# A change to a kernel

A Trainium2 kernel in raw Bass. Each change is traced through the code before it is run; then its result is given, and at the end why.

## The inputs

The reference program's inputs, by name, type and shape:

~~~text
L0_attn_u: float32 [4, 1024, 256]
L0_attn_Wq: float32 [256, 256]
L0_attn_bq: float32 [256]
L0_attn_Wk: float32 [256, 256]
L0_attn_bk: float32 [256]
L0_attn_Wv: float32 [256, 256]
L0_attn_bv: float32 [256]
L0_attn_ssm_k_kernel: float32 [256, 512]
L0_attn_ssm_k_D: float32 [256]
L0_attn_ssm_kernel: float32 [32, 512]
L0_attn_D: float32 [32]
L0_attn_Wo: float32 [256, 256]
L0_attn_bo: float32 [256]
L0_ffn_Wr: float32 [256, 8]
L0_ffn_W1: float32 [8, 256, 1024]
L0_ffn_W2: float32 [8, 1024, 256]
L0_c: float32 [4, 256]
L0_wmod: float32 [256, 1536]
~~~

## The kernel

This version passes the check below. Parts that the changes do not touch are left out, as marked.

~~~python
from contextlib import ExitStack, contextmanager
import numpy as np
import concourse.bass as bass
from concourse import mybir
ALU = mybir.AluOpType
ACT = mybir.ActivationFunctionType
AX = mybir.AxisListType
F32 = mybir.dt.float32
I32 = mybir.dt.int32
U32 = mybir.dt.uint32
F32R = mybir.dt.float32r
P = 128
B, L, D = 4, 1024, 256
TB = L // P
TILES = B * TB
DC = D // P
NJ = 8
HEADS = D // NJ
TAPS = 512
HALF = TAPS
FREQS = 2 * HALF
JT = FREQS // P
JR = JT // 2
JP = JT // 2
CT = HALF // P
OFFS = TAPS // P + 1
TOEP = OFFS * P
PAD = P + TAPS + P
E, F, TOPK = 8, 1024, 2
TOKENS = B * L
CAP = -(-TOKENS * TOPK * 5 // (4 * E))
SLOTS = E * CAP
FC = F // P
GROUP = 256
GT = GROUP // P
GROUPS = CAP // GROUP
PAIRS = (E - 2) // 2
FIRST, PAIR, LAST = range(GROUPS), range(GROUPS, 3 * GROUPS), range(GROUPS, 2 * GROUPS)
PIECE = 512
PIECES = 2 * DC * F // PIECE
PASSES = ((0, 0), (0, 1), (1, 0))
BITS = 30
MODS = 6
SA, CA, GA, SB, CB, GB = range(MODS)
EPS = 1e-5
BANK = 512
ARENA = 27648
def constants():
    block, parity, sample = np.meshgrid(np.arange(CT // 2), np.arange(2), np.arange(P), indexing="ij")
    t = (block * 2 * P + sample * 2 + parity).reshape(HALF, 1)
    m = np.arange(HALF // 2)[None, :]
    angle = 2 * np.pi * ((2 * m + 1) * t % (4 * HALF)) / (4 * HALF)
    forward = np.concatenate([np.cos(angle), -np.sin(angle)], axis=1).astype(np.float32)
    p = np.arange(P)
    same = (p[:, None] // 16) == (p[None, :] // 16)
    token = (np.arange(B)[None, None, :] * L + np.arange(TB)[None, :, None] * P + p[:, None, None])
    return {
        "dft": forward,
        "idft": np.ascontiguousarray(forward.T),
        "ident": np.eye(P, dtype=np.float32),
        "sign": np.stack([1.0 - 2.0 * (p % 2), 2.0 * (p % 2) - 1.0], 1).astype(np.float32),
        "group_ones": same.astype(np.float32),
        "group_before": (same & (p[:, None] < p[None, :])).astype(np.float32),
        "digit_int": np.tile((4 ** np.arange(BITS // 2 - 1, -1, -1)[:, None] * np.arange(1, 4)).ravel().astype(np.int32), (P, 1)),
        "digit_unit": np.tile((4.0 ** np.arange(BITS // 2 - 1, -1, -1)).astype(np.float32), (P, 1)),
        "expert_id": np.tile(np.arange(E, dtype=np.float32), (P, 1)),
        "slot_base": ((p // 16) * CAP).astype(np.float32)[:, None],
        "trash_slot": (token.reshape(P, TILES) + SLOTS + 1).astype(np.float32),
    }
class Chain:
    def __init__(self, eng, sem):
        self.eng, self.sem, self.base, self.n = eng, sem, 0, 0
    def link(self, instruction):
        self.n += 1
        instruction.then_inc(self.sem, 1)
        self.eng.wait_ge(self.sem, self.base + self.n)
    @contextmanager
    def loop(self, times, per):
        start = self.base + self.n
        with self.eng.Fori(0, times) as i:
            self.base, self.n = i * per + start, 0
            yield i
            assert self.n == per, (self.n, per)
        self.base, self.n = start + times * per, 0
def adaln_block(nc, u, w_qkv, b_all, k_taps, kD, ssm, sD, w_out, Wr, W1, W2, cT, wmod, K, out):
    with ExitStack() as ctx:
        def sb(name, shape, dt=F32):
            return ctx.enter_context(nc.sbuf_tensor(name, shape, dt))
        def sem(name):
            return ctx.enter_context(nc.semaphore(name))
# ... lines 91 to 93 left out
        ps = ctx.enter_context(nc.psum_tensor("ps", [P, 8, BANK], F32))
        def parts(name, start, shape):
            size = int(np.prod(shape[1:]))
            return [nc.alloc_sbuf_tensor_at(f"{name}_{part}", shape, F32R, offset=arena_at + 4 * (start + size * i))
                    for i, part in enumerate(("high", "low"))]
        def region(start, size):
            return arena[:, start:start + size]
        R1, R2, FT, IT, KK0, WO0, WQ0, MA0, BI0, T0 = (
            0, 4096, 8192, 12288, 16384, 18432, 18944, 20480, 22528, 23552)
        kkT = region(T0, 1024).rearrange("p (c e) -> p c e", c=CT)
        kk_parity = region(T0 + 1024, 2048)
# ... lines 105 to 107 left out
        kD_row = region(MA0 + PAD + 4 * D, D)
        clamp_a = region(T0 + 3072, D)
        clamp_b = region(T0 + 3328, D)
        x_buf = [region(R1 + 2048 * i, 2048).rearrange("p (t d) -> p t d", t=TB) for i in range(2)]
        hT_buf = [region(R2 + 2048 * i, 2048).rearrange("p (c t) -> p c t", c=DC) for i in range(2)]
        wqkvT = region(WQ0, 1536).rearrange("p (c n) -> p c n", c=DC)
        woT = region(WO0, 512).rearrange("p (c n) -> p c n", c=DC)
        bias = region(BI0, 1024)
        dft = region(FT, 2048).rearrange("p (c m) -> p c m", c=CT)
        idft = region(IT, 2048).rearrange("p (j t) -> p j t", j=JP)
        kk_spec = region(KK0, 2048).rearrange("p (j e) -> p j e", j=JT)
        parity_spec = region(WQ0, 4096)
        spec = region(R1, 4096).rearrange("p (j h e) -> p j h e", j=JT, h=2)
        folded_prod = region(R2, 4096).rearrange("p (o j n) -> p o j n", o=2, j=JP)
        tmp = [region(T0 + 2048 * i, 2048).rearrange("p (j h e) -> p j h e", j=JR, h=2) for i in range(2)]
        k_stage = region(FT + 2048, 2048).rearrange("p (c e) -> p c e", c=TB)
        kv_buf = [region(R1 + 2048 * i, 2048).rearrange("p (t i j) -> p t i j", t=TILES, i=NJ) for i in range(2)]
        kv_parts = [parts(f"kv{i}", FT + 4096 * i, [P, 2048]) for i in range(2)]
        toep_raw = [region(WQ0 + TOEP * i, TOEP) for i in range(2)]
        toep_parts = [parts(f"toep{i}", start, [P, TOEP]) for i, start in enumerate((KK0, MA0))]
        qy = [region(T0 + 512 * g, 512).rearrange("p (t i j) -> p t i j", t=2 * B, i=NJ) for g in range(4)]
        zero = region(T0 + 2048, 2048)
        mod_d = region(R2, 4096).rearrange("p (b m d) -> p b m d", b=B, m=4)
        x_again = [region(FT + 2048 * i, 2048).rearrange("p (t d) -> p t d", t=TB) for i in range(2)]
        yT = region(IT, 2048).rearrange("p (c t) -> p c t", c=DC)
# ... lines 133 to 160 left out
        sign = sb("sign_sb", [P, 2])
# ... lines 162 to 185 left out
        before = sb("before", [P, 1])
# ... lines 187 to 189 left out
        mod_dram = nc.dram_tensor("mod_scratch", [B, 4 * D], F32)
        ssm_dram = nc.dram_tensor("ssm_scratch", [HEADS, PAD], F32)
        xe_dram = nc.dram_tensor("xe_scratch", [SLOTS + TOKENS, D], F32)
        ye_dram = nc.dram_tensor("ye_scratch", [SLOTS, D], F32)
# ... lines 194 to 198 left out
        eps_set, exp_c, siluT_ready, modT_psum, modT_ready, mod_psum, mod_read, mod_ready, mod_out = (
            sem(n) for n in ("eps_set", "exp_c", "siluT_ready", "modT_psum", "modT_ready", "mod_psum", "mod_read",
                             "mod_ready", "mod_out"))
        ident_in = sem("ident_in")
        kkT_ready, kk_spec_psum, ssm_ready, ssm_out = (
            sem(n) for n in ("kkT_ready",
                             "kk_spec_psum", "ssm_ready", "ssm_out"))
        kk_copied = sem("kk_copied")
        x_in = [sem(f"x_in{i}") for i in range(2)]
        var_ready, std_ready, x_shift_ready, h_ready, hT_psum, hT_ready, qkv_psum, qkv_ready = (
            sem(n) for n in ("var_ready", "std_ready", "x_shift_ready", "h_ready", "hT_psum", "hT_ready", "qkv_psum",
                             "qkv_ready"))
        spec_psum, spec_ready, half_sum, half_diff, parity_used, prod_ready, fold_ready, conv_psum, conv_ready, k_turned = (
            sem(n) for n in ("spec_psum", "spec_ready", "half_sum", "half_diff", "parity_used", "prod_ready",
                             "fold_ready", "conv_psum", "conv_ready", "k_turned"))
        toep_in = [sem(f"toep_in{i}") for i in range(2)]
        toep_high, toep_low, kv_ready, kv_high, kv_low, mix_psum, mix_read, zero_set, xe_zeroed, mod_d_in = (
            sem(n) for n in ("toep_high", "toep_low", "kv_ready", "kv_high", "kv_low", "mix_psum", "mix_read", "zero_set", "xe_zeroed", "mod_d_in"))
        x_again_in = [sem(f"x_again_in{i}") for i in range(2)]
        wo_ready, x_ready, yT_psum, yT_ready, attn_psum, x2_ready, var2_ready, std2_ready = (
            sem(n) for n in ("wo_ready", "x_ready", "yT_psum", "yT_ready", "attn_psum", "x2_ready",
                             "var2_ready", "std2_ready"))
        shift_ready, norm2_ready, scaled2, h2_ready, h2T_psum, h2T_ready, logit_psum, logit_ready = (
            sem(n) for n in ("shift_ready", "norm2_ready", "scaled2", "h2_ready", "h2T_psum", "h2T_ready",
# ... lines 223 to 239 left out
        def rows_of(b, lo, hi):
            return tile_view[:, :, bass.ds(b, 1), lo:hi].rearrange("p t o n -> p t (o n)")
        def mod_of(table, b, m, shape):
            return table[:, bass.ds(b, 1), m, :].to_broadcast(shape)
        ALL = [P, TB, D]
        HALF_ROW = TB // 2
        u_tiles = u.rearrange("b (t p) d -> b p t d", p=P)
        out_tiles = out.rearrange("b (t p) d -> b p t d", p=P)
        def stage_end(eng, k):
            eng.drain().then_inc(stage_done[k], 1)
            eng.wait_ge(stage_done[k], 5)
        def backwards(v):
            last = v[:, v.shape[1] - 1:v.shape[1]]
            return bass.AP(last.tensor, last.offset, [last.ap[0], [-1, v.shape[1]]])
        kv_flat = [region(R1 + 2048 * i, 2048) for i in range(2)]
        def by_half(v, half):
            return v.rearrange("p (r o k n) -> p r o k n", r=2, o=2, k=JP // 2)[:, :, half]
        def by_parity(v, parity):
            return v.rearrange("p (r k o n) -> p r k o n", r=2, k=JP // 2, o=2)[:, :, :, parity]
        spec_flat, kk_flat = region(R1, 4096), region(KK0, 2048)
        prod_part = [region(T0, 2048).rearrange("p (o j n) -> p o j n", o=2, j=JP // 2),
                     region(R1 + 2048, 2048).rearrange("p (o j n) -> p o j n", o=2, j=JP // 2)]
        def fold(engine, parity, op):
            for part in range(2):
                dst = folded_prod[:, parity, part * JP // 2:(part + 1) * JP // 2]
                last = engine.tensor_tensor(dst, prod_part[part][:, 0], prod_part[part][:, 1], op)
            last.then_inc(fold_ready, 1)
        def w_piece(q, part, piece):
            table = (w1_parts if piece < PIECES // 2 else w2_parts)[q][part]
            start = PIECE * (piece % (PIECES // 2))
            return table[:, start:start + PIECE].rearrange("p (s f) -> p s f", f=D)
        def raw_piece(q, piece):
            return w_raw[q][:, 2 * piece:2 * piece + 2]
        block = ctx.enter_context(nc.Block())
        @block.sync
        def _(sp):
# ... lines 276 to 284 left out
            sp.dma_start(wqkvT, w_qkv.rearrange("(c p) n -> p c n", p=P)).then_inc(w_qkv_in, 16)
            sp.dma_start(bias, b_all.to_broadcast([P, 4 * D])).then_inc(bias_in, 16)
            sp.wait_ge(ssm_ready, 2)
            sp.dma_start(ssm_dram[:, :], ssm_pad[0:HEADS, :]).then_inc(ssm_out, 16)
            sp.dma_start(idft, K["idft"].rearrange("(j p) t -> p j t", p=P)).then_inc(idft_in, 16)
            for dst, name in ((sign, "sign"), (group_ones, "group_ones"),
                              (group_before, "group_before"), (digit_int, "digit_int"),
                              (digit_unit, "digit_unit"), (expert_id, "expert_id"),
                              (slot_base, "slot_base"), (trash_slot, "trash_slot")):
                sp.dma_start(dst[:], K[name]).then_inc(consts_in, 16)
            sp.dma_start(woT, w_out.rearrange("(c p) n -> p c n", p=P)).then_inc(consts_in, 16)
            sp.dma_start(wr_sb[:], Wr.rearrange("(c p) e -> p c e", p=P)).then_inc(consts_in, 16)
            sp.wait_ge(mod_ready, 1)
            sp.dma_start(mod_dram[:, :], mod_row[0:B, :]).then_inc(mod_out, 16)
            for b in range(2, B):
                sp.wait_ge(hT_psum, 4 * (b - 1))
                sp.dma_start(x_buf[b % 2], u_tiles[b]).then_inc(x_in[b % 2], 16)
            sp.wait_ge(ssm_out, 16)
            sp.wait_ge(mod_out, 16)
            sp.wait_ge(consts_in, 160)
            sp.wait_ge(idft_in, 16)
            stage_end(sp, 0)
            with sp.Fori(0, B) as b:
                sp.wait_ge(conv_ready, CT * b + 2 * CT)
                for parity in range(2):
                    for half in range(2):
                        dst = tile_view[parity::2, half::2, bass.ds(b, 1), 2 * D:3 * D].rearrange("p t o n -> p t (o n)")
                        sp.dma_start(dst, k_stage[half * P // 2:(half + 1) * P // 2, parity::2]).then_inc(k_turned, 16)
            sp.wait_ge(k_turned, 64 * (B + 1))
            stage_end(sp, 1)
            sp.wait_ge(mod_out, 16)
            for b in range(B):
                sp.dma_start(mod_d[:, b].rearrange("p m d -> p (m d)"),
                             mod_dram[b:b + 1, :].to_broadcast([P, 4 * D])).then_inc(mod_d_in, 16)
            for h in range(HEADS):
                if h >= 2:
                    sp.wait_ge(toep_low, h - 1)
                shifted = bass.AP(ssm_dram, h * PAD, [[1, P], [1, TOEP]])
                sp.dma_start(toep_raw[h % 2], shifted).then_inc(toep_in[h % 2], 16)
                if h == 1:
                    sp.wait_ge(zero_set, 1)
                if 1 <= h <= 10:
                    r = SLOTS // 10
                    sp.dma_start(xe_dram[(h - 1) * r:h * r, :].rearrange("(p n) d -> p (n d)", p=P),
                                 zero).then_inc(xe_zeroed, 16)
            sp.wait_ge(xe_zeroed, 160)
            stage_end(sp, 2)
            for b in range(B):
                if b >= 2:
                    sp.wait_ge(x2_ready, b - 1)
# ... lines 335 to 340 left out
            def load_weights(e, q):
                for c in range(DC):
                    sp.dma_start(w_raw[q][:, 4 * c:4 * c + 4],
                                 w1_rows[bass.ds(e, 1), :, c].rearrange("o p s f -> (o p) s f")).then_inc(w_in[q], 16)
                sp.dma_start(w_raw[q][:, 8:16],
                             w2_rows[bass.ds(e, 1)].rearrange("o p c n -> (o p) c n")).then_inc(w_in[q], 16)
            def load_rows(n, s):
                sp.wait_ge(xeT_psum, n + 1)
                sp.dma_start(xe[s], xe_rows[bass.ds(n, 1)].rearrange("o p t d -> (o p) t d")).then_inc(xe_in[s], 16)
            def store_rows(n, s):
                sp.wait_ge(ye_ready, n + 1)
                sp.dma_start(ye_rows[bass.ds(n, 1)].rearrange("o p t d -> (o p) t d"), y_sb[s]).then_inc(ye_out[s], 16)
            def groups(pair, ks):
                for k in ks:
                    e, n = pair * 2 + k // GROUPS, pair * 2 * GROUPS + k
                    if ks is PAIR and k % GROUPS == 0:
                        sp.wait_ge(w_low, PIECES * e)
                        load_weights(e + 1, (k // GROUPS + 1) % 2)
                    if ks is FIRST and k + 2 == GROUPS:
                        sp.wait_ge(rows_out[1], 16 * TILES)
                    if ks is not LAST or k + 2 < 2 * GROUPS:
                        load_rows(n + 2, k % 2)
                    store_rows(n, k % 2)
# ... lines 364 to 373 left out
            for b in range(B):
                for half in range(2):
                    sp.wait_ge(out_ready, 2 * b + half + 1)
                    tiles = slice(half * HALF_ROW, (half + 1) * HALF_ROW)
                    sp.dma_start(out_tiles[b, :, tiles], tile_view[:, tiles, b, 0:D]).then_inc(out_stored, 16)
            sp.wait_ge(out_stored, 16 * 2 * B)
        @block.gpsimd
        def _(pool):
            chain = Chain(pool, chain_g)
            chain.link(nc.gpsimd.memset(ssm_pad[0:HEADS, :], 0.0))
            pool.dma_start(ssm_pad[0:HEADS, P:P + TAPS], ssm).then_inc(ssm_in, 16)
            pool.dma_start(sD_sb[:], sD.rearrange("(h o) -> h o", o=1)).then_inc(ssm_in, 16)
            pool.dma_start(kD_row[0:1, :], kD.rearrange("(o d) -> o d", o=1)).then_inc(kD_in, 16)
            pool.wait_ge(ssm_in, 32)
            nc.gpsimd.tensor_tensor(ssm_pad[0:HEADS, TOEP - 1:TOEP], ssm_pad[0:HEADS, TOEP - 1:TOEP], sD_sb[:],
                                    ALU.add).then_inc(ssm_ready, 2)
            stage_end(pool, 0)
            with pool.Fori(0, B) as b:
                pool.wait_ge(spec_ready, JT * b + JT + 4)
                pool.wait_ge(fold_ready, 2 * b + 2)
                nc.gpsimd.tensor_tensor(by_half(spec_flat, 1), by_parity(parity_spec, 0), by_parity(parity_spec, 1),
                                        ALU.subtract).then_inc(half_diff, 1)
                pool.wait_ge(half_diff, b + 1)
                pool.sem_inc(parity_used, 1)
                pool.wait_ge(prod_ready, b + 1)
                pool.wait_ge(conv_psum, CT * b + 1)
                fold(nc.gpsimd, 1, ALU.subtract)
            stage_end(pool, 1)
            nc.gpsimd.memset(zero, 0.0).then_inc(zero_set, 1)
            with pool.Fori(0, HEADS // 2) as hh:
                for s in range(2):
                    h = hh * 2 + s
                    pool.wait_ge(toep_high, h + 1)
                    nc.gpsimd.tensor_tensor(toep_parts[s][1][:], backwards(toep_raw[s]), toep_parts[s][0][:].bitcast(F32),
                                            ALU.subtract).then_inc(toep_low, 1)
                    for g in range(4):
                        pool.wait_ge(kv_high, 4 * h + g + 1)
                        quarter = slice(512 * g, 512 * g + 512)
                        nc.gpsimd.tensor_tensor(kv_parts[s][1][:, quarter], kv_flat[s][:, quarter],
                                                kv_parts[s][0][:, quarter].bitcast(F32), ALU.subtract).then_inc(kv_low, 1)
            stage_end(pool, 2)
            def prepare_row(b):
                s = b % 2
                if b >= 2:
                    pool.wait_ge(x2_ready, b - 1)
                nc.gpsimd.tensor_tensor(wo_gated[s], woT, mod_d[:, b, 0:1, :].to_broadcast([P, DC, D]), ALU.mult).then_inc(wo_ready, 1)
                nc.gpsimd.tensor_tensor(bo_gated[s], bias[:, 3 * D:4 * D], mod_d[:, b, 0, :], ALU.mult).then_inc(wo_ready, 1)
                pool.wait_ge(wo_ready, 2 * b + 2)
                pool.wait_ge(x_again_in[s], 16 * (b // 2 + 1))
                nc.gpsimd.tensor_tensor(x_again[s], x_again[s], bo_gated[s].unsqueeze(1).to_broadcast(ALL), ALU.add).then_inc(x_ready, 1)
            pool.wait_ge(mod_d_in, 16 * B)
            prepare_row(0)
            prepare_row(1)
            for b in range(B):
                pool.wait_ge(scaled2, b + 1)
                h2 = rows_of(b, 2 * D, 3 * D)
                nc.gpsimd.tensor_tensor(h2, h2, mod_d[:, b, 1:2, :].to_broadcast(ALL), ALU.add).then_inc(h2_ready, 1)
                if b + 2 < B:
                    prepare_row(b + 2)
            stage_end(pool, 3)
            def weights_low(e, q, pieces):
                for piece in pieces:
                    pool.wait_ge(w_high, PIECES * e + piece + 1)
                    nc.gpsimd.tensor_tensor(w_piece(q, 1, piece), raw_piece(q, piece), w_piece(q, 0, piece).bitcast(F32),
                                            ALU.subtract).then_inc(w_low, 1)
            for e in range(2):
                weights_low(e, e, range(PIECES))
            stage_end(pool, 4)
            pool.wait_ge(xe_zeroed, 160)
            for r in range(2):
                for tile in range(TILES):
                    nc.gpsimd.indirect_dma_start(
                        xe_dram[:, :], bass.IndirectOffsetOnAxis(ap=to_slot[r][:, tile:tile + 1], axis=0),
                        qkv[:, tile, 2 * D:3 * D], None).then_inc(rows_out[r], 16)
            with pool.Fori(0, PAIRS) as pair:
                for q in range(2):
                    weights_low(pair * 2 + q + 2, q, range(PIECES))
            def gather(r, tile, source, signal):
                nc.gpsimd.indirect_dma_start(
                    qkv[:, tile, 2 * D * (1 - r):2 * D * (1 - r) + D], None, source,
                    bass.IndirectOffsetOnAxis(ap=from_slot[r][:, tile:tile + 1], axis=0)).then_inc(signal, 16)
# ... lines 455 to 467 left out
            for b in range(B):
                pool.wait_ge(low_rows_in[b], 16 * TB)
                for half in range(2):
                    pool.wait_ge(high_rows_in[b][half], 16 * HALF_ROW)
        @block.scalar
        def _(act):
            def copy(dst, src):
                return nc.scalar.activation(dst, src, ACT.Copy)
            act.wait_ge(c_in, 16)
            nc.scalar.activation(c_exp[:], c_sb[:], ACT.Exp, scale=-1.0).then_inc(exp_c, 1)
            act.wait_ge(eps_set, 1)
            for b in range(B):
# ... lines 480 to 494 left out
                if b == 0:
                    for half in range(2):
                        act.wait_ge(kk_spec_psum, half + 1)
                        nc.scalar.activation(kk_parity[:, 1024 * half:1024 * half + 1024],
                                             ps[:, 4 + 2 * half:6 + 2 * half].rearrange("p a n -> p (a n)"),
                                             ACT.Copy, scale=1.0 / HALF).then_inc(kk_copied, 1)
            stage_end(act, 0)
            def spec_out(b):
                for j in range(JT):
                    act.wait_ge(spec_psum, JT * b + j + 1)
                    if j == 0:
                        act.wait_ge(parity_used, 2 * b + 2)
                    copy(parity_spec[:, BANK * j:BANK * (j + 1)], ps[:, j % 4]).then_inc(spec_ready, 1)
            def conv_out(b):
                for c in range(CT):
                    act.wait_ge(conv_psum, CT * b + c + 2)
                    if c == 0:
                        act.wait_ge(k_turned, 64 * b + 64)
                    copy(k_stage[:, c::CT], ps[:, 4 + c].rearrange("p (h e) -> p h e", h=2)).then_inc(conv_ready, 1)
            spec_out(0)
            spec_out(1)
            with act.Fori(0, B - 2) as b:
                spec_out(b + 2)
                conv_out(b)
            conv_out(B - 2)
            conv_out(B - 1)
            stage_end(act, 1)
            with act.Fori(0, HEADS // 2) as hh:
                for s in range(2):
                    h = hh * 2 + s
                    act.wait_ge(toep_in[s], 16 * hh + 16)
                    act.wait_ge(mix_psum, 4 * h + 1)
                    copy(toep_parts[s][0][:], backwards(toep_raw[s])).then_inc(toep_high, 1)
                    for g in range(4):
                        act.wait_ge(kv_ready, 4 * h + g + 1)
                        quarter = slice(512 * g, 512 * g + 512)
                        copy(kv_parts[s][0][:, quarter], kv_flat[s][:, quarter]).then_inc(kv_high, 1)
            stage_end(act, 2)
            def y_turned(b):
                for g in range(4):
                    act.wait_ge(yT_psum, 4 * b + g + 1)
                    copy(yT[:, g // 2, (g % 2) * BANK:(g % 2 + 1) * BANK], ps[:, 4 + g % 2]).then_inc(yT_ready, 1)
            def normalize(b):
                act.wait_ge(var2_ready, b + 1)
                nc.scalar.activation(std[:], mean_var[:, :, 1], ACT.Sqrt, bias=eps[:]).then_inc(std2_ready, 1)
                act.wait_ge(shift_ready, b + 1)
                for t in range(TB):
                    last = nc.scalar.activation(tile_view[:, t, b, 2 * D:3 * D], tile_view[:, t, b, D:2 * D], ACT.Identity,
                                                scale=std[:, t:t + 1], bias=shift[:, t:t + 1])
                last.then_inc(norm2_ready, 1)
            def h2_turned(b):
                for g in range(4):
                    act.wait_ge(h2T_psum, 4 * b + g + 1)
                    copy(h2T[:, g // 2, (g % 2) * BANK:(g % 2 + 1) * BANK], ps[:, 6 + g % 2]).then_inc(h2T_ready, 1)
            y_turned(0)
            normalize(0)
# ... lines 551 to 559 left out
            def weights_high(e, q, pieces):
                for piece in pieces:
                    copy(w_piece(q, 0, piece), raw_piece(q, piece)).then_inc(w_high, 1)
            for e in range(2):
                act.wait_ge(w_in[e], 48)
                weights_high(e, e, range(PIECES))
            stage_end(act, 4)
            def weight_rows(b):
                act.wait_ge(low_rows_in[b], 16 * TB)
                for t in range(TB):
                    tile = t * B + b
                    row = qkv[:, tile, 2 * D:3 * D]
                    last = nc.scalar.activation(row, row, ACT.Copy, scale=weight[0][:, tile:tile + 1])
                last.then_inc(weighted, 1)
            def groups(pair, ks):
                for k in ks:
# ... lines 576 to 579 left out
                    if ks is not LAST or g < GROUPS - 1:
                        act.wait_ge(xeT_psum, n + 4)
                        copy(xeT_parts[0][:], ps[:, 6]).then_inc(xeT_high, 1)
                    if ks is PAIR and g < 4:
                        q = (k // GROUPS + 1) % 2
# ... lines 585 to 590 left out
            act.wait_ge(xeT_psum, 3)
            copy(xeT_parts[0][:], ps[:, 6]).then_inc(xeT_high, 1)
            groups(0, FIRST)
            with act.Fori(0, PAIRS) as pair:
# ... lines 595 to 597 left out
        def _(dve):
            chain = Chain(dve, chain_v)
            link = chain.link
            def tt(o, a, b_, op):
                return nc.vector.tensor_tensor(o, a, b_, op)
            def x_stats(b):
                dve.wait_ge(x_in[b % 2], 16 * (b // 2 + 1))
                if b >= 1:
                    dve.wait_ge(h_ready, b)
                for t in range(TB):
                    last = nc.vector.bn_stats(stats[:, t, :], x_buf[b % 2][:, t, :])
                link(last)
                for t in range(TB):
                    last = nc.vector.bn_aggr(mean_var[:, t, :], stats[:, t, :])
                last.then_inc(var_ready, 1)
                dve.wait_ge(std_ready, b + 1)
                link(nc.vector.reciprocal(std[:], std[:]))
                dve.wait_ge(var_ready, b + 1)
                nc.vector.scalar_tensor_tensor(shift[:], mean_var[:, :, 0], -1.0, std[:], ALU.mult, ALU.mult).then_inc(x_shift_ready, 1)
                dve.wait_ge(x_shift_ready, b + 1)
            def qkv_out(b):
                for t in range(TB):
                    dve.wait_ge(qkv_psum, TB * b + t + 1)
                    bank = 4 + 2 * (t % 2)
                    tt(qkv[:, t * B + b, :], ps[:, bank:bank + 2].rearrange("p a n -> p (a n)")[:, 0:3 * D], bias[:, 0:3 * D],
                       ALU.add).then_inc(qkv_ready, 1)
                    if b == 0 and t == 1:
                        dve.wait_ge(kk_copied, 2)
            dve.sem_inc(spec_ready, 4)
            dve.sem_inc(parity_used, 2)
            dve.sem_inc(fold_ready, 2)
            dve.sem_inc(k_turned, 64)
            dve.sem_inc(conv_ready, CT)
            dve.sem_inc(conv_psum, 1)
            dve.sem_inc(mix_read, 8)
            dve.sem_inc(mix_psum, 5)
            dve.sem_inc(ye_psum, 1)
            dve.sem_inc(xeT_psum, 2)
            for s in range(2):
                dve.sem_inc(ye_out[s], 16)
            nc.vector.memset(eps[:], EPS).then_inc(eps_set, 1)
            dve.wait_ge(exp_c, 1)
            link(nc.vector.tensor_scalar_add(c_exp[:], c_exp[:], 1.0))
# ... lines 641 to 661 left out
                link(nc.vector.tensor_scalar_add(clamp_a[0:B, :], clamp_a[0:B, :], -1.0))
                last = tt(v, clamp_a[0:B, :], clamp_b[0:B, :], ALU.mult)
                if m == GA - 2:
                    link(last)
            last.then_inc(mod_ready, 1)
            dve.wait_ge(bias_in, 16)
            for b in range(B):
                qkv_out(b)
                if b == 0:
                    for half, op in enumerate((ALU.add, ALU.subtract)):
                        tt(by_half(kk_flat, half), by_parity(kk_parity, 0), by_parity(kk_parity, 1), op)
                if b + 2 < B:
                    x_stats(b + 2)
            stage_end(dve, 0)
            re, im = slice(0, JR), slice(JR, JT)
            PR = [P, JR, 2, D]
            k_re = kk_spec[:, re].unsqueeze(2).to_broadcast(PR)
            k_im = kk_spec[:, im].unsqueeze(2).to_broadcast(PR)
            with chain.loop(B, 4) as b:
                dve.wait_ge(spec_ready, JT * b + JT + 4)
                dve.wait_ge(fold_ready, 2 * b + 2)
                tt(by_half(spec_flat, 0), by_parity(parity_spec, 0), by_parity(parity_spec, 1), ALU.add).then_inc(half_sum, 1)
                dve.wait_ge(half_sum, b + 1)
                dve.sem_inc(parity_used, 1)
                dve.wait_ge(half_diff, b + 1)
                nc.vector.scalar_tensor_tensor(spec[:, re, 1], spec[:, im, 0], sign[:, 1:2], spec[:, re, 1], ALU.mult, ALU.add)
                link(nc.vector.scalar_tensor_tensor(spec[:, im, 1], spec[:, re, 0], sign[:, 0:1], spec[:, im, 1], ALU.mult, ALU.add))
                tt(tmp[0], k_re, spec[:, re], ALU.mult)
                link(tt(tmp[1], k_im, spec[:, im], ALU.mult))
                link(tt(tmp[0], tmp[0], tmp[1], ALU.subtract))
                tt(tmp[1], k_re, spec[:, im], ALU.mult)
                link(tt(spec[:, re], k_im, spec[:, re], ALU.mult))
                tt(spec[:, im], tmp[1], spec[:, re], ALU.add).then_inc(prod_ready, 1)
                dve.wait_ge(prod_ready, b + 1)
                dve.wait_ge(conv_psum, CT * b + 1)
                fold(nc.vector, 0, ALU.add)
            stage_end(dve, 1)
            def products(h, s):
                for g in range(4):
                    tiles = slice(8 * g, 8 * g + 8)
                    k_i = qkv[:, tiles, bass.ds(h * NJ + 2 * D, NJ)].unsqueeze(3).to_broadcast([P, 8, NJ, NJ])
                    v_j = qkv[:, tiles, bass.ds(h * NJ + D, NJ)].unsqueeze(2).to_broadcast([P, 8, NJ, NJ])
                    tt(kv_buf[s][:, tiles], k_i, v_j, ALU.mult).then_inc(kv_ready, 1)
            def gate_and_sum(h, s):
                for g in range(4):
                    tiles = slice(8 * g, 8 * g + 8)
                    q_i = qkv[:, tiles, bass.ds(h * NJ, NJ)].unsqueeze(3).to_broadcast([P, 8, NJ, NJ])
                    dve.wait_ge(mix_psum, 4 * h + g + 6)
                    tt(qy[g], ps[:, 4 * s + g].rearrange("p (t i j) -> p t i j", t=8, i=NJ), q_i,
                       ALU.mult).then_inc(mix_read, 1)
                    dve.wait_ge(mix_read, 4 * h + g + 1 + 8)
                    dve.sem_inc(waited, 1)
                    nc.vector.tensor_reduce(qkv[:, tiles, bass.ds(h * NJ, NJ)],
                                            qy[g].rearrange("p t i j -> p t j i"), AX.X, ALU.add)
# ... lines 716 to 743 left out
            def scale_rows(b):
                dve.wait_ge(norm2_ready, b + 1)
                h2 = rows_of(b, 2 * D, 3 * D)
                tt(h2, h2, mod_d[:, b, 2:3, :].to_broadcast(ALL), ALU.mult).then_inc(scaled2, 1)
            def logits_out(b):
                dve.wait_ge(logit_psum, b + 1)
                dst = logits.rearrange("p (t b) e -> p t b e", b=B)[:, :, b, :]
                nc.vector.tensor_copy(dst, ps[:, 6, 0:TB * E].rearrange("p (t e) -> p t e", t=TB)).then_inc(logit_ready, 1)
            dve.wait_ge(mod_d_in, 16 * B)
            residual(0)
            scale_rows(0)
# ... lines 755 to 762 left out
            TE = [P, TILES, E]
            link(nc.vector.tensor_reduce(row_max, logits, AX.X, ALU.max))
            tt(logits, logits, row_max.unsqueeze(2).to_broadcast(TE), ALU.subtract).then_inc(centred, 1)
            dve.wait_ge(exp_done, 1)
            link(nc.vector.tensor_reduce(row_sum, probs, AX.X, ALU.add))
# ... lines 768 to 788 left out
            def chunked(v, r):
                return v.rearrange("p (q r b) e -> p r q b e", r=2, b=B)[:, r]
# ... lines 791 to 840 left out
            def add_low_rows(b):
                dve.wait_ge(weighted, b + 1)
                rows, x2 = rows_of(b, 2 * D, 3 * D), rows_of(b, D, 2 * D)
                link(tt(rows, rows, mod_of(mod_d, b, 3, ALL), ALU.mult))
                link(tt(x2, x2, rows, ALU.add))
            def groups(pair, ks):
                for k in ks:
                    n = pair * 2 * GROUPS + k
                    for a in range(4):
                        dve.wait_ge(hid_high, 4 * n + a + 1)
                        part = slice(512 * a, 512 * a + 512)
                        nc.vector.scalar_tensor_tensor(hid_parts[1][:, part], ps[:, a], 0.0, hid_parts[0][:, part].bitcast(F32),
                                                       ALU.max, ALU.subtract).then_inc(hid_low, 1)
                    if ks is not LAST or k < 2 * GROUPS - 1:
                        dve.wait_ge(xeT_high, n + 2)
                        tt(xeT_parts[1][:], ps[:, 6], xeT_parts[0][:].bitcast(F32), ALU.subtract).then_inc(xeT_low, 1)
                    dve.wait_ge(ye_psum, n + 2)
                    dve.wait_ge(ye_out[k % 2], (pair * GROUPS + k // 2 + 1) * 16)
# ... lines 859 to 862 left out
            dve.wait_ge(xeT_high, 1)
            tt(xeT_parts[1][:], ps[:, 6], xeT_parts[0][:].bitcast(F32), ALU.subtract).then_inc(xeT_low, 1)
            groups(0, FIRST)
            with dve.Fori(0, PAIRS) as pair:
                groups(pair, PAIR)
            groups(PAIRS, LAST)
            for b in range(B):
                for half in range(2):
                    dve.wait_ge(high_rows_in[b][half], 16 * HALF_ROW)
                    for t in range(half * HALF_ROW, (half + 1) * HALF_ROW):
                        tile = t * B + b
# ... lines 874 to 881 left out
        def _(pe):
# ... lines 883 to 896 left out
            def h_transposes(b):
                pe.wait_ge(h_ready, b + 1)
                for g in range(4):
                    half, dc = g // 2, g % 2
                    if b >= 1:
                        pe.wait_ge(hT_ready, 4 * (b - 1) + g + 1)
                    for t in range(4):
                        last = transpose(ps[:, g, t * P:(t + 1) * P],
                                         x_buf[b % 2][:, half * 4 + t, dc * P:(dc + 1) * P], ident[:])
                    last.then_inc(hT_psum, 1)
            def qkv_products(b, half):
                pe.wait_ge(hT_ready, 4 * b + 2 * half + 2)
                for tb in range(half * TB // 2, (half + 1) * TB // 2):
                    bank = 4 + 2 * (tb % 2)
# ... lines 911 to 942 left out
            def forward(b):
                for n in range(JT):
                    j, parity = n // 2, n % 2
                    pe.wait_ge(spec_ready, JT * b + n + 1)
                    for c in range(parity, CT, 2):
                        halves = tile_view[:, c::CT, bass.ds(b, 1), 2 * D:3 * D].rearrange("p h o n -> p h (o n)")
                        last = mm(ps[:, n % 4].rearrange("p (h e) -> p h e", h=2), dft[:, c, j * P:(j + 1) * P], halves,
                                  start=c == parity, stop=c == CT - 2 + parity)
                    last.then_inc(spec_psum, 1)
            def inverse(b):
                pe.wait_ge(fold_ready, 2 * b + 4)
                for c in range(CT):
                    for j in range(JP):
                        if j == 0:
                            pe.wait_ge(conv_ready, CT * b + c + 1)
                        last = mm(ps[:, 4 + c], idft[:, j, c * P:(c + 1) * P], folded_prod[:, c % 2, j],
                                  start=j == 0, stop=j == JP - 1)
                    last.then_inc(conv_psum, 1)
            forward(0)
            forward(1)
            with pe.Fori(0, B - 2) as b:
                forward(b + 2)
                inverse(b)
            inverse(B - 2)
            inverse(B - 1)
# ... lines 968 to 1036 left out
            with pe.Fori(0, BITS // 2) as i:
                pe.wait_ge(count_ready, i + 1)
                mm(ps[:, 1, 0:3], group_ones[:], count[:], start=True, stop=True).then_inc(count_psum, 1)
            pe.wait_ge(count_ready, BITS // 2 + 1)
            mm(ps[:, 1, 0:1], group_ones[:], count[:, 0:1], start=True, stop=True).then_inc(count_psum, 1)
            for n in (2, 3):
                pe.wait_ge(count_ready, BITS // 2 + n)
                mm(ps[:, 1, 0:1], group_before[:], row_total[:], start=True, stop=True).then_inc(count_psum, 1)
            pe.wait_ge(slots_ready, 1)
            for par in range(2):
# ... lines 1047 to 1049 left out
            def transpose_rows(count, s):
                pe.wait_ge(xe_in[s], 16 * count)
                for dc in range(DC):
                    for t in range(GT):
                        last = transpose(ps[:, 6, dc * GROUP + t * P:dc * GROUP + (t + 1) * P],
                                         xe[s][:, t, dc * P:(dc + 1) * P], ident[:])
                last.then_inc(xeT_psum, 1)
# ... lines 1057 to 1089 left out
def kernel(**inputs):
# ... lines 1091 to 1112 left out
    for name, a in laid_out.items():
        a = np.ascontiguousarray(a)
        arrays[f"in_{name}"] = a
        args.append(nc.dram_tensor(f"in_{name}", a.shape, mybir.dt.from_np(a.dtype), kind="ExternalInput").ap())
    for name, a in constants().items():
        arrays[f"const_{name}"] = a
        tables[name] = nc.dram_tensor(f"const_{name}", a.shape, mybir.dt.from_np(a.dtype), kind="ExternalInput").ap()
    out = nc.dram_tensor("out", [B, L, D], F32, kind="ExternalOutput").ap()
# ... lines 1121 to 1124 left out
~~~

## The check

Each version is built for the chip and then run in the instruction-level simulator with its race detector on. The run must end, and the outputs must be finite and agree with the reference within bounds. A version can fail by a data race, a semaphore race, a deadlock, NaN or inf, wrong values, a read of memory that it has not written, or a refusal by the build. The simulator fills memory that was never written with NaN and refuses most reads of bytes that still belong to an earlier tile. The race detector takes semaphore waits and drains, with what follows from them, as order. Queue order serves between TensorE's matmuls and transposes, except in the row-tile case below; on another engine it does not order a compute instruction's write after an earlier compute instruction's read, whatever the distance. It also counts as data races, when nothing orders them, two engines on one PSUM bank and 32-partition quadrant, reads included; two matmuls from different row tiles of one tiling mode into one bank and quadrant; and two Pool instructions in which different Q7 cores both read or both write the same 16 partitions, the cores being counted from each operand's start partition. A wait on an engine's compute instruction covers its earlier compute instructions. Most reads of SBUF or PSUM bytes last written under another tensor's name are refused, padding included.

## Change 1, to the kernel above

~~~diff
--- before.py
+++ after.py
@@ -45,6 +45,7 @@
 EPS = 1e-5
 BANK = 512
 ARENA = 27648
+SPLIT = 168
 def constants():
     block, parity, sample = np.meshgrid(np.arange(CT // 2), np.arange(2), np.arange(P), indexing="ij")
     t = (block * 2 * P + sample * 2 + parity).reshape(HALF, 1)
@@ -116,9 +117,9 @@
         dft = region(FT, 2048).rearrange("p (c m) -> p c m", c=CT)
         idft = region(IT, 2048).rearrange("p (j t) -> p j t", j=JP)
         kk_spec = region(KK0, 2048).rearrange("p (j e) -> p j e", j=JT)
-        parity_spec = region(WQ0, 4096)
+        parity_spec = region(WQ0, 4096).rearrange("p (j h e) -> p j h e", j=JT, h=2)
         spec = region(R1, 4096).rearrange("p (j h e) -> p j h e", j=JT, h=2)
-        folded_prod = region(R2, 4096).rearrange("p (o j n) -> p o j n", o=2, j=JP)
+        folded_prod = region(R2, 4096).rearrange("p (j h e) -> p j h e", j=JT, h=2)
         tmp = [region(T0 + 2048 * i, 2048).rearrange("p (j h e) -> p j h e", j=JR, h=2) for i in range(2)]
         k_stage = region(FT + 2048, 2048).rearrange("p (c e) -> p c e", c=TB)
         kv_buf = [region(R1 + 2048 * i, 2048).rearrange("p (t i j) -> p t i j", t=TILES, i=NJ) for i in range(2)]
@@ -208,9 +209,8 @@
         var_ready, std_ready, x_shift_ready, h_ready, hT_psum, hT_ready, qkv_psum, qkv_ready = (
             sem(n) for n in ("var_ready", "std_ready", "x_shift_ready", "h_ready", "hT_psum", "hT_ready", "qkv_psum",
                              "qkv_ready"))
-        spec_psum, spec_ready, half_sum, half_diff, parity_used, prod_ready, fold_ready, conv_psum, conv_ready, k_turned = (
-            sem(n) for n in ("spec_psum", "spec_ready", "half_sum", "half_diff", "parity_used", "prod_ready",
-                             "fold_ready", "conv_psum", "conv_ready", "k_turned"))
+        spec_psum, spec_ready, parity_used, fold_ready, conv_psum, conv_ready, k_turned = (
+            sem(n) for n in ("spec_psum", "spec_ready", "parity_used", "fold_ready", "conv_psum", "conv_ready", "k_turned"))
         toep_in = [sem(f"toep_in{i}") for i in range(2)]
         toep_high, toep_low, kv_ready, kv_high, kv_low, mix_psum, mix_read, zero_set, xe_zeroed, mod_d_in = (
             sem(n) for n in ("toep_high", "toep_low", "kv_ready", "kv_high", "kv_low", "mix_psum", "mix_read", "zero_set", "xe_zeroed", "mod_d_in"))
@@ -252,18 +252,40 @@
             last = v[:, v.shape[1] - 1:v.shape[1]]
             return bass.AP(last.tensor, last.offset, [last.ap[0], [-1, v.shape[1]]])
         kv_flat = [region(R1 + 2048 * i, 2048) for i in range(2)]
-        def by_half(v, half):
-            return v.rearrange("p (r o k n) -> p r o k n", r=2, o=2, k=JP // 2)[:, :, half]
-        def by_parity(v, parity):
-            return v.rearrange("p (r k o n) -> p r k o n", r=2, k=JP // 2, o=2)[:, :, :, parity]
-        spec_flat, kk_flat = region(R1, 4096), region(KK0, 2048)
-        prod_part = [region(T0, 2048).rearrange("p (o j n) -> p o j n", o=2, j=JP // 2),
-                     region(R1 + 2048, 2048).rearrange("p (o j n) -> p o j n", o=2, j=JP // 2)]
-        def fold(engine, parity, op):
-            for part in range(2):
-                dst = folded_prod[:, parity, part * JP // 2:(part + 1) * JP // 2]
-                last = engine.tensor_tensor(dst, prod_part[part][:, 0], prod_part[part][:, 1], op)
-            last.then_inc(fold_ready, 1)
+        def parity_tiles(v, parity):
+            return v.rearrange("p (j o) h e -> p o j h e", o=2)[:, parity]
+        kk_parity_view = kk_parity.rearrange("p (j h e) -> p j h e", j=JT, h=1)
+        kk_view = kk_spec.unsqueeze(2)
+        real, imag = slice(0, JR), slice(JR, JT)
+        def join_parities(engine, dst, src, part, e):
+            even, odd = (parity_tiles(src[:, part, :, e], o) for o in range(2))
+            mid = part.start + JR // 2
+            engine.tensor_tensor(dst[:, part.start:mid, :, e], even, odd, ALU.add)
+            return engine.tensor_tensor(dst[:, mid:part.stop, :, e], even, odd, ALU.subtract)
+        def spectral_product(eng, engine, link, b, e, width):
+            eng.wait_ge(spec_ready, JT * b + JT + 4)
+            join_parities(engine, spec, parity_spec, real, e)
+            link(join_parities(engine, spec, parity_spec, imag, e))
+            eng.sem_inc(parity_used, 1)
+            engine.scalar_tensor_tensor(spec[:, real, 1, e], spec[:, imag, 0, e], sign[:, 1:2], spec[:, real, 1, e], ALU.mult, ALU.add)
+            link(engine.scalar_tensor_tensor(spec[:, imag, 1, e], spec[:, real, 0, e], sign[:, 0:1], spec[:, imag, 1, e], ALU.mult, ALU.add))
+            shape = [P, JR, 2, width]
+            k_re, k_im = (kk_view[:, part, :, e].to_broadcast(shape) for part in (real, imag))
+            s_re, s_im, t0, t1 = spec[:, real, :, e], spec[:, imag, :, e], tmp[0][:, :, :, e], tmp[1][:, :, :, e]
+            engine.tensor_tensor(t0, k_re, s_re, ALU.mult)
+            link(engine.tensor_tensor(t1, k_im, s_im, ALU.mult))
+            link(engine.tensor_tensor(t0, t0, t1, ALU.subtract))
+            engine.tensor_tensor(t1, k_re, s_im, ALU.mult)
+            link(engine.tensor_tensor(s_re, k_im, s_re, ALU.mult))
+            link(engine.tensor_tensor(s_im, t1, s_re, ALU.add))
+            if b >= 1:
+                eng.wait_ge(conv_psum, CT * b)
+            for parity, op in enumerate((ALU.add, ALU.subtract)):
+                for part, v in enumerate((t0, s_im)):
+                    j = parity * JP + part * JP // 2
+                    last = engine.tensor_tensor(folded_prod[:, j:j + JP // 2, :, e], v[:, 0:JP // 2], v[:, JP // 2:JP], op)
+            link(last)
+            eng.sem_inc(fold_ready, 1)
         def w_piece(q, part, piece):
             table = (w1_parts if piece < PIECES // 2 else w2_parts)[q][part]
             start = PIECE * (piece % (PIECES // 2))
@@ -312,16 +334,15 @@
                         sp.dma_start(dst, k_stage[half * P // 2:(half + 1) * P // 2, parity::2]).then_inc(k_turned, 16)
             sp.wait_ge(k_turned, 64 * (B + 1))
             stage_end(sp, 1)
-            sp.wait_ge(mod_out, 16)
-            for b in range(B):
-                sp.dma_start(mod_d[:, b].rearrange("p m d -> p (m d)"),
-                             mod_dram[b:b + 1, :].to_broadcast([P, 4 * D])).then_inc(mod_d_in, 16)
             for h in range(HEADS):
                 if h >= 2:
                     sp.wait_ge(toep_low, h - 1)
                 shifted = bass.AP(ssm_dram, h * PAD, [[1, P], [1, TOEP]])
                 sp.dma_start(toep_raw[h % 2], shifted).then_inc(toep_in[h % 2], 16)
                 if h == 1:
+                    for b in range(B):
+                        sp.dma_start(mod_d[:, b].rearrange("p m d -> p (m d)"),
+                                     mod_dram[b:b + 1, :].to_broadcast([P, 4 * D])).then_inc(mod_d_in, 16)
                     sp.wait_ge(zero_set, 1)
                 if 1 <= h <= 10:
                     r = SLOTS // 10
@@ -388,16 +409,8 @@
             nc.gpsimd.tensor_tensor(ssm_pad[0:HEADS, TOEP - 1:TOEP], ssm_pad[0:HEADS, TOEP - 1:TOEP], sD_sb[:],
                                     ALU.add).then_inc(ssm_ready, 2)
             stage_end(pool, 0)
-            with pool.Fori(0, B) as b:
-                pool.wait_ge(spec_ready, JT * b + JT + 4)
-                pool.wait_ge(fold_ready, 2 * b + 2)
-                nc.gpsimd.tensor_tensor(by_half(spec_flat, 1), by_parity(parity_spec, 0), by_parity(parity_spec, 1),
-                                        ALU.subtract).then_inc(half_diff, 1)
-                pool.wait_ge(half_diff, b + 1)
-                pool.sem_inc(parity_used, 1)
-                pool.wait_ge(prod_ready, b + 1)
-                pool.wait_ge(conv_psum, CT * b + 1)
-                fold(nc.gpsimd, 1, ALU.subtract)
+            for b in range(B):
+                spectral_product(pool, nc.gpsimd, chain.link, b, slice(SPLIT, D), D - SPLIT)
             stage_end(pool, 1)
             nc.gpsimd.memset(zero, 0.0).then_inc(zero_set, 1)
             with pool.Fori(0, HEADS // 2) as hh:
@@ -504,10 +517,10 @@
                     act.wait_ge(spec_psum, JT * b + j + 1)
                     if j == 0:
                         act.wait_ge(parity_used, 2 * b + 2)
-                    copy(parity_spec[:, BANK * j:BANK * (j + 1)], ps[:, j % 4]).then_inc(spec_ready, 1)
+                    copy(parity_spec[:, j].rearrange("p h e -> p (h e)"), ps[:, j % 4]).then_inc(spec_ready, 1)
             def conv_out(b):
                 for c in range(CT):
-                    act.wait_ge(conv_psum, CT * b + c + 2)
+                    act.wait_ge(conv_psum, CT * b + c + 1)
                     if c == 0:
                         act.wait_ge(k_turned, 64 * b + 64)
                     copy(k_stage[:, c::CT], ps[:, 4 + c].rearrange("p (h e) -> p h e", h=2)).then_inc(conv_ready, 1)
@@ -625,10 +638,8 @@
                         dve.wait_ge(kk_copied, 2)
             dve.sem_inc(spec_ready, 4)
             dve.sem_inc(parity_used, 2)
-            dve.sem_inc(fold_ready, 2)
             dve.sem_inc(k_turned, 64)
             dve.sem_inc(conv_ready, CT)
-            dve.sem_inc(conv_psum, 1)
             dve.sem_inc(mix_read, 8)
             dve.sem_inc(mix_psum, 5)
             dve.sem_inc(ye_psum, 1)
@@ -668,33 +679,13 @@
             for b in range(B):
                 qkv_out(b)
                 if b == 0:
-                    for half, op in enumerate((ALU.add, ALU.subtract)):
-                        tt(by_half(kk_flat, half), by_parity(kk_parity, 0), by_parity(kk_parity, 1), op)
+                    join_parities(nc.vector, kk_view, kk_parity_view, real, slice(0, D))
+                    join_parities(nc.vector, kk_view, kk_parity_view, imag, slice(0, D))
                 if b + 2 < B:
                     x_stats(b + 2)
             stage_end(dve, 0)
-            re, im = slice(0, JR), slice(JR, JT)
-            PR = [P, JR, 2, D]
-            k_re = kk_spec[:, re].unsqueeze(2).to_broadcast(PR)
-            k_im = kk_spec[:, im].unsqueeze(2).to_broadcast(PR)
-            with chain.loop(B, 4) as b:
-                dve.wait_ge(spec_ready, JT * b + JT + 4)
-                dve.wait_ge(fold_ready, 2 * b + 2)
-                tt(by_half(spec_flat, 0), by_parity(parity_spec, 0), by_parity(parity_spec, 1), ALU.add).then_inc(half_sum, 1)
-                dve.wait_ge(half_sum, b + 1)
-                dve.sem_inc(parity_used, 1)
-                dve.wait_ge(half_diff, b + 1)
-                nc.vector.scalar_tensor_tensor(spec[:, re, 1], spec[:, im, 0], sign[:, 1:2], spec[:, re, 1], ALU.mult, ALU.add)
-                link(nc.vector.scalar_tensor_tensor(spec[:, im, 1], spec[:, re, 0], sign[:, 0:1], spec[:, im, 1], ALU.mult, ALU.add))
-                tt(tmp[0], k_re, spec[:, re], ALU.mult)
-                link(tt(tmp[1], k_im, spec[:, im], ALU.mult))
-                link(tt(tmp[0], tmp[0], tmp[1], ALU.subtract))
-                tt(tmp[1], k_re, spec[:, im], ALU.mult)
-                link(tt(spec[:, re], k_im, spec[:, re], ALU.mult))
-                tt(spec[:, im], tmp[1], spec[:, re], ALU.add).then_inc(prod_ready, 1)
-                dve.wait_ge(prod_ready, b + 1)
-                dve.wait_ge(conv_psum, CT * b + 1)
-                fold(nc.vector, 0, ALU.add)
+            for b in range(B):
+                spectral_product(dve, nc.vector, link, b, slice(0, SPLIT), SPLIT)
             stage_end(dve, 1)
             def products(h, s):
                 for g in range(4):
@@ -950,12 +941,12 @@
                                   start=c == parity, stop=c == CT - 2 + parity)
                     last.then_inc(spec_psum, 1)
             def inverse(b):
-                pe.wait_ge(fold_ready, 2 * b + 4)
+                pe.wait_ge(fold_ready, 2 * b + 2)
                 for c in range(CT):
                     for j in range(JP):
                         if j == 0:
                             pe.wait_ge(conv_ready, CT * b + c + 1)
-                        last = mm(ps[:, 4 + c], idft[:, j, c * P:(c + 1) * P], folded_prod[:, c % 2, j],
+                        last = mm(ps[:, 4 + c], idft[:, j, c * P:(c + 1) * P], folded_prod[:, c % 2 * JP + j].rearrange("p h e -> p (h e)"),
                                   start=j == 0, stop=j == JP - 1)
                     last.then_inc(conv_psum, 1)
             forward(0)
~~~

### Trace

1. The diff, hunk by hunk.
   - `SPLIT = 168` is new.
   - `parity_spec` (WQ0, 4096) and `folded_prod` (R2, 4096) become `p j h e` views, with j=8, h=2, e=256.
   - Semaphores `half_sum`, `half_diff` and `prod_ready` go.
   - `by_half`, `by_parity`, `spec_flat`, `kk_flat`, `prod_part` and `fold` go. `parity_tiles`, `join_parities` and `spectral_product` come in.
   - SP: the `mod_d` loads (R2) move from the head of stage 2 to h == 1, and the second `mod_out` wait goes.
   - Pool and DVE: their stage 1 loops become Python loops over `spectral_product`, on columns 168:256 and 0:168.
   - ACT: the `parity_spec` destination is re-expressed, and the `conv_out` threshold is one lower.
   - DVE: the initial `fold_ready` +2 and `conv_psum` +1 go, and `kk_spec` is joined by `join_parities`.
   - PE: `inverse` waits for `2 * b + 2` and indexes `folded_prod` by flat tile.

2. Constants: JT = 8, JR = 4, JP = 4, CT = 4, B = 4, D = 256. `forward` writes tile n with j = n//2 and parity n%2, so real tiles 0..3 are (j0 even, j0 odd, j1 even, j1 odd) and imaginary tiles are 4..7. ACT's `parity_spec[:, j].rearrange("p h e -> p (h e)")` is 512 contiguous words at 512*j, the same bytes as before.

3. Does the join give the old layout? For `real`, start 0 and mid 2: `even` is tiles 0,2 and `odd` is 1,3. Sums go to 0:2 and differences to 2:4. For `imag`, start 4 and mid 6: sums go to 4:6 and differences to 6:8. The old `by_parity` read tile 4r+2k+o and `by_half` wrote 4r+2o+k, which is identical. For `kk`, h=1 gives 256-word tiles of the 2048-word `kk_parity`, and the old n was 2048/8 = 256. It reads after `dve.wait_ge(kk_copied, 2)`, issued at t == 1 of `qkv_out(0)`. The values agree.

4. Does the fold agree? `j = parity * JP + part * JP // 2` gives 0, 2, 4, 6. Part 0 reads `t0` (T0, old `prod_part[0]`). Part 1 reads `s_im` (spec tiles 4:8 = R1+2048, old `prod_part[1]`). The halves are 0:2 and 2:4. PE reads `c % 2 * JP + j`: for c=3, j=1 it is tile 5, where the old `[:, 1, 1]` was word (4+1)*512. They match.

5. Order inside one engine, DVE at b=0. The four join instructions write disjoint tiles and are read only after `link`.
   - The first `scalar_tensor_tensor` writes real h=1 from imag h=0. The second writes imag h=1 from real h=0, so neither touches what the other writes. Both precede a link.
   - `t0` and `t1` are linked, then `t0 = t0 - t1` is linked before `t1` is overwritten.
   - `s_re = k_im*s_re` follows links covering all earlier readers of `s_re`. The `k_re*s_im` beside it touches only `t1` and `s_im`.
   - `s_im = t1 + s_re` is linked before the folds read it.
   - `link(last)` covers all four folds, so the b=1 pass may overwrite `spec` and `tmp`.
   
   No write-after-read is left to queue order. The same sequence holds on Pool, where the Trainium skill's GPSIMD page says consecutive instructions are no barrier between cores. Every dependence there has a completed semaphore wait between, and all operands start at partition 0.

6. Do the two engines meet? DVE touches e 0:168 of `spec`, `tmp` and `folded_prod`; Pool touches 168:256. Every written operand carries `e`. The second h plane is also sliced by `e`, so the sign correction stays in its own columns. Shared reads are `parity_spec`, `kk_spec` and `sign`. `kk_spec` is finished by DVE before `stage_end(dve, 0)`, and `sign` is covered by `sp.wait_ge(consts_in, 160)` before SP's stage end. Both therefore come before Pool's first read.

7. Can `parity_used` be met by the wrong increments? It starts at 2. ACT at b=1 needs 4, so both b=0 joins. DVE cannot add its b=1 increment first, because that join needs `spec_ready` 8+8+4 = 20, hence ACT's b=1 copies. For b=2 it needs 6 and for b=3 it needs 8, by the same argument. The increment follows a `link` wait, so the `parity_spec` reads have ended.

8. Can `fold_ready` be met by one engine twice? `inverse(0)` needs 2. DVE's second increment lies behind `wait_ge(conv_psum, 4)`, which only `inverse(0)` can satisfy. `inverse(2)` needs 6, and a fourth increment from either engine needs `conv_psum` 12, made by `inverse(2)`. So each wait needs one increment from each engine for its b. The same wait protects `folded_prod` from being overwritten under PE: b=1 needs 4, the last matmuls of `inverse(0)`.

9. Is `conv_psum` consistent? The initial +1 is gone. ACT waits CT*b+c+1, being 1 for b=0, c=0 and 16 for b=3, c=3, and PE makes 16 in total. The product waits CT*b where it used to be CT*b+1 with the offset. All printed users moved together. SP's `conv_ready` CT*b+8 and PE's CT*b+c+1 keep their initial 4.

10. Deadlock, with deeper coupling at b ≥ 1? DVE's b=1 fold waits for `inverse(0)`, which follows `forward(2)`. `forward(2)` needs `spec_ready` 24, so 20 real copies, so ACT's b=2 copies, so `parity_used` 6. That is given by the b=1 joins before the fold's wait. Middle trip: the b=2 joins need the b=1 folds, which need `conv_psum` 4. PE runs `inverse(0)` before `forward(3)`, so this resolves. Last trip: the b=3 fold needs 12 from `inverse(2)`, which needs `fold_ready` 6 and `conv_ready` up to 12 from `conv_out(1)`. `conv_out(1)` follows `spec_out(3)`, which needs `parity_used` 8, given at the b=2 joins. No cycle.

11. Chain counts: Pool has n=1 after its memset, then adds 7 links per b, every wait equal to its own total. On DVE the static links continue `base + n`, and a later `chain.loop` starts from that sum. Both are straight Python counts.

12. The `mod_d` move. R2 holds `folded_prod` until `stage_end(…, 1)`. In stage 2 the printed users are R1, FT..., KK0, WQ0, MA0 and T0, none in 4096..8191. `mod_dram` was completed at `sp.wait_ge(mod_out, 16)` in stage 0, so the removed wait was redundant. Pool and DVE both wait `mod_d_in` 16*B = 64 in stage 3, and exactly four DMAs raise it. `toep_raw` loads keep their own semaphores, and `zero_set` is still waited before zeroing.

13. Legality. `tensor_tensor` operands are at most three free dims: even is [2,2,168] with steps 1024, 256, 1, and the broadcast `k_re` is [4,2,168] with steps 256, 0, 1. The Trainium skill's DVE state page names three 3-D patterns for that layout, so they fit. The `scalar_tensor_tensor` operands have two free dims. No Pool operand is in PSUM. New on Pool is `scalar_tensor_tensor` with a [P,1] pointer: the Trainium skill does not say whether Pool takes that instruction, and no printed line settles it. Nothing printed refuses it.

14. Removed names: no printed line still uses `half_sum`, `half_diff`, `prod_ready`, `spec_flat`, `kk_flat`, `re` or `im`. The left-out lines cannot be checked. No race, cycle or value error was found. The riskiest access is the `folded_prod` overwrite under PE, closed by `eng.wait_ge(conv_psum, CT * b)`. The remaining doubt is the build's view of the Pool `scalar_tensor_tensor`. The forecast is a pass.

Verdict before the run: it passes the check (chance of passing: 80 in 100).

### Result

The version was refused by the build.

~~~text
ValueError: I-484: Engine Pool is invalid for TensorScalarPtr instruction. Must be DVE. A scalar_tensor_tensor runs only on the Vector engine (DVE), and the compiler refuses the program. Use nc.vector.scalar_tensor_tensor
  line 1112, in kernel: adaln_block(nc, *args, tables, out)
  line 401, in adaln_block: @block.gpsimd
  line 413, in _: spectral_product(pool, nc.gpsimd, chain.link, b, slice(SPLIT, D), D - SPLIT)
  line 270, in spectral_product: engine.scalar_tensor_tensor(spec[:, real, 1, e], spec[:, imag, 0, e], sign[:, 1:2], spec[:, real, 1, e], ALU.mult, ALU.add)
~~~

## Trying a fix

The build refuses a `scalar_tensor_tensor` on Pool: it becomes TensorScalarPtr, which "Must be DVE". Line 413 calls `spectral_product` with `nc.gpsimd`, and line 270 is the first of its two sign corrections; the next one, on `spec[:, imag, 1, e]`, has the same fault. Change 1 moved both onto Pool by sharing the helper. Step 13 left this instruction as a doubt only. Pool's half must form the same multiply and add from `tensor_tensor`, with `sign` broadcast, which Pool already runs. The product needs scratch: the Pool columns of `tmp[0]` are free until `t0` is written, and the previous folds were linked. A link must stand between multiply and add. DVE keeps its fused form, so the column split stays.

~~~diff
--- before.py
+++ after.py
@@ -268,6 +268,13 @@
             link(join_parities(engine, spec, parity_spec, imag, e))
             eng.sem_inc(parity_used, 1)
-            engine.scalar_tensor_tensor(spec[:, real, 1, e], spec[:, imag, 0, e], sign[:, 1:2], spec[:, real, 1, e], ALU.mult, ALU.add)
-            link(engine.scalar_tensor_tensor(spec[:, imag, 1, e], spec[:, real, 0, e], sign[:, 0:1], spec[:, imag, 1, e], ALU.mult, ALU.add))
+            if e.start == 0:
+                engine.scalar_tensor_tensor(spec[:, real, 1, e], spec[:, imag, 0, e], sign[:, 1:2], spec[:, real, 1, e], ALU.mult, ALU.add)
+                link(engine.scalar_tensor_tensor(spec[:, imag, 1, e], spec[:, real, 0, e], sign[:, 0:1], spec[:, imag, 1, e], ALU.mult, ALU.add))
+            else:
+                sign_re, sign_im = (sign[:, i:i + 1].unsqueeze(2).to_broadcast([P, JR, width]) for i in (1, 0))
+                engine.tensor_tensor(tmp[0][:, :, 0, e], spec[:, imag, 0, e], sign_re, ALU.mult)
+                link(engine.tensor_tensor(tmp[0][:, :, 1, e], spec[:, real, 0, e], sign_im, ALU.mult))
+                engine.tensor_tensor(spec[:, real, 1, e], spec[:, real, 1, e], tmp[0][:, :, 0, e], ALU.add)
+                link(engine.tensor_tensor(spec[:, imag, 1, e], spec[:, imag, 1, e], tmp[0][:, :, 1, e], ALU.add))
             shape = [P, JR, 2, width]
             k_re, k_im = (kk_view[:, part, :, e].to_broadcast(shape) for part in (real, imag))
~~~

No Pool `scalar_tensor_tensor` remains. Multiplying by a sign of plus or minus one is exact, so the values match. The first link orders the scratch reads after their writes, and the second frees `tmp[0]` before `t0` overwrites it. Pool now makes eight links per b, which `Chain` counts itself. All operands start at partition 0. The remaining risks are the broadcast of two unit dimensions and a fault that the refusal hid. A pass is likely. Chance of passing: 86 in 100.

The patched version passed the check.

The run confirms that the build accepts Pool's split sign correction and its broadcast of `sign`, though the patched version was not run on a chip. The patch cures the fault for the check and keeps the column split; Pool spends two more instructions and one more link per b. "Pool's half must form" them from `tensor_tensor` is too strong: DVE could correct Pool's columns behind semaphores. The branch `e.start == 0` stands in for the engine.

## Why change 1 failed

The deciding rule is the build's own: a fused `scalar_tensor_tensor` may be issued only on the Vector engine. Before the change both sign corrections were written `nc.vector.scalar_tensor_tensor(...)`, which fixed their engine. Once they are issued through the parameter `engine`, each caller of `spectral_product` decides it, and nothing in the helper keeps the fused form off Pool.

On a chip. The build refuses this version, so no program exists and nothing reaches a chip.

The trace in hindsight. Step 13 went wrong. It reached the deciding instruction, wrote "no printed line settles it. Nothing printed refuses it", and step 14 forecast a pass on that absence of a rule.

The printed code offered a hint, though not proof. Every printed `scalar_tensor_tensor` in the old kernel is issued through `nc.vector`, while Pool's printed compute instructions are `memset` and `tensor_tensor`. In the printed code the change is the first to put the fused form on Pool, and knowing the engine rule would have decided the case.

Step 13 is also loose where it carries "three 3-D patterns" from the DVE state page over to Pool: that page describes the Vector engine's layouts. The patched version keeps the join, product and fold shapes on both engines and passes. The ordering steps 5 to 10 name no fault, and the patched version keeps their waits and adds one link on Pool for the split sign correction.

To carry over. When a helper takes the engine as a parameter, check every instruction in it against each engine that calls it; a `scalar_tensor_tensor` may be issued only on the Vector engine.
